# A change to a kernel

A Trainium2 kernel in raw Bass. Each change is traced through the code before it is run; then its result is given, and at the end why.

## The inputs

From the reference program:

~~~python
kernel_name = 'mk_xattn_ffn_d4_seqx_r4_f731e7'
~~~

The reference program's inputs, by name, type and shape:

~~~text
x: float32 [2, 1024, 256]
ctx_1024: float32 [2, 64, 256]
itok_BxS_8_8191: int32 [2, 1024]
itok_BxS2_1_8191: int32 [2, 64]
mask_BxSxS2_if1: int32 [2, 1024, 64]
L0_xattn_w_cq: float32 [256]
L0_xattn_b_cq: float32 []
L0_xattn_w_c: float32 [256]
L0_xattn_b_c: float32 []
L0_xattn_w_q: float32 [256]
L0_xattn_b_q: float32 []
L0_xattn_W_l: float32 [256, 1024]
L0_xattn_b_l: float32 [256]
L0_ffn_wqkv: float32 [2, 256, 1536]
L0_ffn_q_scale: float32 [2, 64]
L0_ffn_k_scale: float32 [2, 64]
L0_ffn_wo: float32 [2, 512, 256]
L0_ffn_ln_g: float32 [2, 256]
L0_ffn_ln_b: float32 [2, 256]
L0_ffn_w1: float32 [2, 256, 1364]
L0_ffn_b1: float32 [2, 1364]
L0_ffn_w2: float32 [2, 682, 256]
L0_ffn_b2: float32 [2, 256]
L1_ffn_w_router: float32 [8, 256]
L1_ffn_w_gate: float32 [512, 256]
L1_ffn_w_down: float32 [8, 256, 512]
L2_xattn_w_q: float32 [256, 256]
L2_xattn_b_q: float32 [256]
L2_xattn_w_k: float32 [256, 256]
L2_xattn_b_k: float32 [256]
L2_xattn_w_v: float32 [256, 256]
L2_xattn_b_v: float32 [256]
L2_xattn_w_o: float32 [256, 256]
L2_xattn_b_o: float32 [256]
L2_ffn_clip_x: float32 [1]
L2_ffn_clip_down: float32 [1]
L2_ffn_w_gate: float32 [704, 256]
L2_ffn_w_up: float32 [704, 256]
L2_ffn_w_down: float32 [256, 704]
L3_xattn_W_q: float32 [256, 256]
L3_xattn_W_k: float32 [256, 256]
L3_xattn_W_v: float32 [256, 256]
L3_xattn_W_o: float32 [256, 256]
L3_ffn_gate_w: float32 [256, 8]
L3_ffn_w1: float32 [8, 256, 512]
L3_ffn_w2: float32 [8, 512, 256]
~~~

## The kernel

This version passes the check below. Parts that the changes do not touch are left out, as marked.

~~~python
from contextlib import ExitStack
import numpy as np
import concourse.bass as bass
from concourse import mybir
ALU = mybir.AluOpType
ACT = mybir.ActivationFunctionType
AX = mybir.AxisListType
F32 = mybir.dt.float32
BF16 = mybir.dt.bfloat16
I32 = mybir.dt.int32
U32 = mybir.dt.uint32
P = 128
BATCH, SEQ, D = 2, 1024, 256
CTX = 64
# ... lines 15 to 18 left out
MASKED = -1e30
# ... lines 20 to 22 left out
        self.sem, self.base, self.per = sem, LIFT, 0
# ... lines 24 to 26 left out
    def at(self, turn, k=1):
        return turn * self.per + (self.base + k)
    def before(self, turn, k=1):
# ... lines 30 to 34 left out
        self.sem = sem
    def begin(self, engine):
        self.engine, self.n = engine, 0
        engine.sem_clear(self.sem)
    def link(self, instruction):
        self.n += 1
        instruction.then_inc(self.sem, 1)
        self.engine.wait_ge(self.sem, self.n)
# ... lines 43 to 56 left out
        self.cT_psum = new("cT_psum")
        self.c_ready = new("c_ready")
        self.cT_ready = new("cT_ready")
        self.prep_psum = new("prep_psum")
        self.c_kept = new("c_kept")
        self.scores_psum = new("scores_psum")
        self.max_ready = new("max_ready")
        self.probs_ready = new("probs_ready")
# ... lines 65 to 75 left out
        self.sums_psum = new("sums_psum")
# ... lines 77 to 108 left out
        self.logits_psum = new("logits_psum")
        self.routed = new("routed")
        self.placed = new("placed")
# ... lines 112 to 122 left out
        self.hidden_psum = new("hidden_psum")
        self.gate_done = new("gate_done")
        self.hidden_ready = new("hidden_ready")
        self.bias_added = new("bias_added")
        self.ones_set = new("ones_set")
# ... lines 128 to 140 left out
def build(nc, dram, out):
    with ExitStack() as ctx:
        def sem(name):
            return ctx.enter_context(nc.semaphore(name))
# ... lines 145 to 193 left out
def begin(per, *signals):
    for n in signals:
        n.each(per)
# ... lines 197 to 291 left out
        self.given, self.loaded, self.all = given, e.dma_sem(f"{stage}_loaded"), 16 * len(given)
# ... lines 293 to 348 left out
def l0_xattn(e, given, x_loaded, ffn):
    nc, s, d, ps = e.nc, e.s, e.dram, e.ps
    with ExitStack() as ctx:
# ... lines 352 to 384 left out
        C_BANK, SCORES, MIX, MIX_T, OUT, PROBS_T = 0, 1, 2, 4, 5, 7
# ... lines 386 to 393 left out
        with nc.Block(no_gpsimd_drain=True) as block:
# ... lines 395 to 408 left out
            def _(pe):
# ... lines 410 to 415 left out
                def transposes(it):
                    pe.wait_ge(s.c_ready.sem, s.c_ready.at(it))
                    pe.wait_ge(s.cT_ready.sem, s.cT_ready.before(it))
# ... lines 419 to 421 left out
                    mm.then_inc(s.cT_psum.sem, 1)
                def scores(it):
                    pe.wait_ge(s.cT_ready.sem, s.cT_ready.at(it))
                    pe.wait_ge(s.probs_ready.sem, s.probs_ready.before(it, 2))
                    pe.matmul(ps[SCORES][:, 0:BATCH * CTX], e.ones[:], q_bias[:], start=True, stop=False, skip_group_check=True)
                    for b in range(BATCH):
                        own = slice(b * CTX, (b + 1) * CTX)
# ... lines 429 to 440 left out
                def mix(it):
                    pe.wait_ge(s.probsT_ready.sem, s.probsT_ready.at(it))
                    pe.wait_ge(s.mix_ready.sem, s.mix_ready.before(it))
                    for b in range(BATCH):
                        own = slice(b * CTX, (b + 1) * CTX)
# ... lines 446 to 455 left out
                def project(it):
                    pe.wait_ge(s.x_done.sem, s.x_done.before(it))
                    for b in range(BATCH):
                        own = slice(b * CTX, (b + 1) * CTX)
# ... lines 460 to 465 left out
                def first(one, two, three):
# ... lines 467 to 469 left out
                    pe.wait_ge(s.ones_set.sem, s.ones_set.at(0))
# ... lines 471 to 493 left out
            def _(act_):
                def copy_c(it):
                    act_.wait_ge(s.cT_psum.sem, s.cT_psum.at(it))
                    act_.wait_ge(s.scores_psum.sem, s.scores_psum.before(it))
                    act_.wait_ge(s.cT_kept.sem, s.cT_kept.before(it))
                    nc.scalar.copy(e.cT[:].rearrange("p b c n -> p (b c n)"), ps[C_BANK]).then_inc(s.cT_ready.sem, 1)
                def exp(it):
                    act_.wait_ge(s.max_ready.sem, s.max_ready.at(it))
                    act_.wait_ge(s.probsT_psum.sem, s.probsT_psum.before(it))
                    for b in range(BATCH):
                        nc.scalar.activation(a[:, b, :], ps[SCORES][:, b * CTX:(b + 1) * CTX], ACT.Exp,
                                             bias=nmax[:, bass.ds(it + b * TILES, 1)],
                                             accum_out=a_sum[:, bass.ds(it + b * TILES, 1)]).then_inc(s.probs_ready.sem, 1)
# ... lines 507 to 536 left out
            def _(v):
                def normal(it):
                    v.wait_ge(s.cT_psum.sem, s.cT_psum.before(it))
# ... lines 540 to 544 left out
                    c.then_inc(s.c_ready.sem, 1)
                def maxima(it):
                    v.wait_ge(s.scores_psum.sem, s.scores_psum.at(it))
                    v.tensor_reduce(nmax[:].rearrange("p (b t) -> p b t", b=BATCH)[:, :, bass.ds(it, 1)],
                                    ps[SCORES][:, 0:BATCH * CTX].rearrange("p (b n) -> p b n", b=BATCH), AX.X, ALU.max, negate=True)\
                     .then_inc(s.max_ready.sem, 1)
                def divide(it):
                    v.wait_ge(s.probs_ready.sem, s.probs_ready.at(it, 2))
                    dve.link(v.reciprocal(a_rec[:].unsqueeze(2), a_sum[:].rearrange("p (b t) -> p b t", b=BATCH)[:, :, it:it + 1]))
                    v.tensor_tensor(a[:], a[:], a_rec[:].unsqueeze(2).broadcast_to((P, BATCH, CTX)), ALU.mult).then_inc(s.scaled.sem, 1)
# ... lines 555 to 568 left out
                def queries():
# ... lines 570 to 575 left out
                    v.wait_ge(s.prep_psum.sem, s.prep_psum.at(0))
# ... lines 577 to 609 left out
            def _(p):
                pool.begin(p)
                p.memset(e.ones[:], 1.0).then_inc(s.ones_set.sem, 1)
                pool.link(p.memset(e.neg_half[:], -0.5))
                group_stats_pool(e, p, 0)
                for it in range(TILES):
                    p.wait_ge(s.c_ready.sem, s.c_ready.at(it))
# ... lines 617 to 619 left out
                    p.wait_ge(s.cT_ready.sem, s.cT_ready.at(it))
# ... lines 621 to 634 left out
        with nc.Block(no_gpsimd_drain=True) as block:
            @block.vector
            def _(v):
                dve.begin(v)
                v.tensor_reduce(top[:], nmax[:].rearrange("p (b t) -> p b t", b=BATCH), AX.X, ALU.min, negate=True)\
                 .then_inc(s.max_ready.sem, 1)
                turned_maximum_dve(e, v, gtop[:], gtop_row[:], BATCH, 2)
                v.tensor_scalar(ngtop[:], ps[2][:, P:P + BATCH], -1.0, None, ALU.mult).then_inc(s.max_ready.sem, 1)
                v.wait_ge(s.sums_psum.sem, s.sums_psum.at(0, 1))
                v.tensor_copy(weighted[:], ps[1][:, 0:D]).then_inc(s.mix_ready.sem, 1)
                dve.link(v.reciprocal(rden[:], ps[0][:, 0:BATCH]))
                v.wait_ge(s.sums_psum.sem, s.sums_psum.at(0, 2))
# ... lines 647 to 653 left out
            def _(act_):
                act_.wait_ge(s.max_ready.sem, s.max_ready.at(0, 2))
# ... lines 656 to 658 left out
                ex.then_inc(s.probs_ready.sem, 1)
# ... lines 660 to 669 left out
            def _(pe):
                pe.wait_ge(s.cT_kept.sem, s.cT_kept.base)
                turned_maximum_pe(e, pe, top[:], gtop_row[:], BATCH, 2)
                pe.wait_ge(s.probs_ready.sem, s.probs_ready.at(0))
# ... lines 674 to 680 left out
                mm.then_inc(s.sums_psum.sem, 1)
                pe.wait_ge(s.mix_ready.sem, s.mix_ready.at(0))
                for ch in range(DCH):
                    for b in range(BATCH):
                        own = slice(b * P // BATCH, (b + 1) * P // BATCH)
                        mm = pe.matmul(ps[3 + b][:, ch:ch + 1], weighted[own, ch * P:(ch + 1) * P], e.ones[own, 0:1],
                                       start=ch == 0, stop=True, skip_group_check=True)
                mm.then_inc(s.sums_psum.sem, 1)
        for n in (s.allreduce, s.maxima_turned, s.maximum_spread, s.probs_ready, s.sums_psum, s.max_ready, s.mix_ready):
            n.close()
HEADS, DH = 8, 64
# ... lines 692 to 703 left out
    for at, first, n in ((0, 0, FULL), (FULL, HID, FULL), (2 * FULL, FULL, LAST), (2 * FULL + GATES_AT, HID + FULL, LAST)):
# ... lines 705 to 714 left out
class AttentionEnd:
# ... lines 716 to 730 left out
    def add(self, v, t):
        e, dve, own = self.e, self.e.chain["dve"], self.e.x[:, t::TILES, :]
# ... lines 733 to 740 left out
        v.tensor_tensor(e.mean_var[:, t::TILES, :], e.mean_var[:, t::TILES, :],
                        e.zero_eps[:].unsqueeze(1).broadcast_to((P, BATCH, 2)), ALU.add).then_inc(self.added.sem, 1)
# ... lines 743 to 748 left out
def l0_ffn(e, ffn):
    nc, s, d, ps = e.nc, e.s, e.dram, e.psum
    dve, act, pool = (e.chain[n] for n in ("dve", "act", "pool"))
    with ExitStack() as ctx:
# ... lines 753 to 800 left out
        before = AttentionEnd(e, ffn)
# ... lines 802 to 838 left out
        with nc.Block(no_gpsimd_drain=True) as block:
# ... lines 840 to 850 left out
            def _(p):
# ... lines 852 to 865 left out
                def widened(m):
                    p.wait_ge(s.rden_ready.sem, s.rden_ready.at(m.turn, m.k))
                    p.wait_ge(s.mixT_psum.sem, s.mixT_psum.at(m.turn, m.k - 1))
                    p.tensor_tensor(rden_wide[:].rearrange("p (h x) -> p h x", x=DH), rden[:, m.b, :].unsqueeze(2).broadcast_to((P, HEADS, DH)),
                                    e.ones[:, 0:1].unsqueeze(2).broadcast_to((P, HEADS, DH)), ALU.mult).then_inc(s.rden_wide.sem, 1)
# ... lines 871 to 914 left out
            def _(pe):
# ... lines 916 to 938 left out
                def scores(m):
                    pe.wait_ge(s.qT_ready.sem, s.qT_ready.at(m.turn, m.k))
                    pe.wait_ge(s.kT_ready.sem, s.kT_ready.at(m.turn, m.k))
                    for g in range(2):
                        if g == 1:
                            pe.wait_ge(s.h2T_ready.sem, s.h2T_ready.at(m.turn, m.k - 1))
                        for half in range(2):
                            for n in range(2):
                                own, j = slice(n * DH, (n + 1) * DH), 2 * g + half
# ... lines 948 to 951 left out
                def probs_transposed(m):
                    for j in range(4):
                        pe.wait_ge(s.probs_ready.sem, s.probs_ready.at(m.turn, 4 * (m.k - 1) + j + 1))
# ... lines 955 to 1081 left out
            def _(a):
# ... lines 1083 to 1114 left out
                def probs(m):
                    for slot in range(HEADS):
# ... lines 1117 to 1120 left out
                        if slot % 2:
                            ex.then_inc(s.probs_ready.sem, 1)
# ... lines 1123 to 1184 left out
            def _(v):
# ... lines 1186 to 1237 left out
                def maxima(m):
# ... lines 1239 to 1242 left out
                    v.wait_ge(s.probs_ready.sem, s.probs_ready.at(m.turn, 4 * (m.k - 2)))
# ... lines 1244 to 1247 left out
                    for j in range(4):
# ... lines 1249 to 1252 left out
                        for half in range(2):
                            slot = 2 * j + half
                            low = v.tensor_tensor_reduce(work[:, m.b, slot, :], ps[:, SCORES + j, half * 2 * P:(half + 1) * 2 * P], mask,
                                                         scale[:, m.b, slot:slot + 1], HUGE, ALU.add, ALU.min, accum_out=bias[:, m.b, slot:slot + 1])
                        low.then_inc(s.bias_ready.sem, 1)
# ... lines 1258 to 1260 left out
                def reciprocals(m):
                    v.wait_ge(s.probs_ready.sem, s.probs_ready.at(m.turn, 4 * m.k))
# ... lines 1263 to 1293 left out
                def gated(m, pair):
# ... lines 1295 to 1297 left out
                    for j in (2 * pair, 2 * pair + 1):
                        col, of = 2 * DCH + j, 2 * (j % 2) * P
                        own = units(j)
# ... lines 1301 to 1393 left out
        end(turns, *four, s.scores_psum, s.probs_ready, s.probsT_psum, s.bias_ready, s.pT_act, s.pT_dve, s.hid_psum, s.gate_ready, s.ff_ready)
# ... lines 1395 to 1403 left out
CHOICES = 2
ITEMS = ALL_TILES * CHOICES
WIDTH = 3
CAPACITY_TILES = -(-CAPACITY // P)
DROPPING_TILES = EXPERTS * CAPACITY_TILES
# ... lines 1409 to 1411 left out
def expert_constants():
    rows = [np.arange(MAX_TILES + 1) * P, np.arange(P) - (P - 1), np.arange(ITEMS) + 1, np.arange(EXPERTS) * CAPACITY_TILES * P]
    at = np.cumsum([0] + [len(r) for r in rows])
    return np.concatenate(rows), [slice(int(a), int(b)) for a, b in zip(at[:-1], at[1:])]
class Moe(Ahead):
    def __init__(self, e, ctx, stage, router, *weights):
# ... lines 1418 to 1420 left out
        self.const = sb("constants", [P, len(expert_constants()[0])])
        self.p_col = sb("p_col", [P, 1])
        self.tri32 = sb("tri32", [P, P])
        self.weights = [sb(n, shape) for n, shape, _ in weights]
        super().__init__(e, stage, [(self.router[:, :, 0:EXPERTS], router), (self.number, "expert_number"), (self.const, "expert_constants"),
                                    (self.p_col, "p_col"), (self.tri32, "tri")] + [(w, of) for w, (_, _, of) in zip(self.weights, weights)])
PAIRS = ALL_TILES // 2
class Plan:
    def __init__(self, e, ctx, stage, n_tiles, row_width):
        sb = memory(e, ctx, stage)
        self.c_all = sb("c_all", [P, ALL_TILES, D])
        self.weights = sb("weights", [P, ITEMS])
        self.token = sb("token", [P, n_tiles], U32)
        self.to_pair = sb("to_pair", [P, n_tiles], U32)
        self.rows = sb("rows", [P, n_tiles, row_width])
        self.expert_of = sb("expert_of", [P, n_tiles], I32)
        self.table = e.nc.dram_tensor(f"{stage}_table", (ALL_TILES * P, row_width), F32).ap()
        self.pairs = e.nc.dram_tensor(f"{stage}_pairs", (P * ITEMS, D), F32).ap()
        self.in_pairs = self.pairs.rearrange("(p i) d -> p i d", i=ITEMS)
        self.table_kept = e.dma_sem(f"{stage}_table_kept")
        self.cleared = e.dma_sem(f"{stage}_cleared")
# ... lines 1442 to 1447 stand in the diff
        sb = memory(e, ctx, stage)
        E8 = EXPERTS
        every = (P, ALL_TILES, E8)
        self.cT = sb("cT", [P, ALL_TILES, DCH, P])
        self.chosen = sb("chosen", every, BF16)
        self.hots = sb("hots", [P, ALL_TILES, CHOICES, E8])
        self.comb = sb("comb", every)
        self.number = sb("expert_number", [P, E8])
        if spare:
            for_rows, for_scan, for_values = spare
            self.in_row = for_rows[:, 0:ITEMS * P].rearrange("p (i n) -> p i n", n=P)
            self.scan = for_scan[:].rearrange("p (n t x) -> p n t x", n=2, x=E8)
            self.values = for_values[:].rearrange("p (c t x) -> p c t x", c=CHOICES, x=E8)
        else:
            self.in_row = sb("in_row", [P, ITEMS, P], BF16)
# ... lines 1463 to 1474 left out
        self.slot = sb("slot", [P, ITEMS])
        self.in_tile = sb("in_tile", [P, ITEMS, n_tiles], BF16)
        self.high = sb("high", [P, ITEMS])
        self.low = sb("low", [P, ITEMS])
        self.place = sb("place", [P, ITEMS, 2, n_tiles], BF16)
        self.of_slot = sb("of_slot", [P, 2, n_tiles])
        self.tile = sb("tile", [P, n_tiles])
        self.empty = sb("empty", [P, n_tiles])
        self.pair_f = sb("pair_f", [P, n_tiles])
        if not self.dropping:
# ... lines 1485 to 1487 left out
            self.past = sb("past", [P, n_tiles, E8])
            self.expert_f = sb("expert_f", [P, n_tiles])
# ... lines 1490 to 1493 left out
    def logits(self, pe, t, place):
        e = self.e
        for ch in range(DCH):
            mm = pe.matmul(e.ps[self.LOGITS][:, place * EXPERTS:place * EXPERTS + P], self.cT[:, t, ch, :], self.given.router[:, ch, :],
                           start=ch == 0, stop=ch == DCH - 1, skip_group_check=True)
        return mm
    def sums(self, pe):
        e, s, n8 = self.e, self.e.s, ALL_TILES * EXPERTS
        pe.wait_ge(s.routed.sem, s.routed.at(0))
        pe.matmul(e.ps[self.SUMS][:, 0:n8], self.tri[:], flat(self.chosen[:]), start=True, stop=True, skip_group_check=True)
        pe.matmul(e.ps[self.SUMS][:, n8:2 * n8], self.ones_bf[:], flat(self.chosen[:]), start=True, stop=True, skip_group_check=True)\
          .then_inc(s.sums_psum.sem, 1)
# ... lines 1506 to 1516 stand in the diff
        of = self.values[:, 0, :, :] if self.dropping else self.pair[:, 1, :]
        e.nc.scalar.activation(of, of, ACT.Exp).then_inc(s.probs_ready.sem, 1)
    def assign(self, v, dve, turn):
        s, ps, given, E8, n8 = self.e.s, self.e.ps, self.given, EXPERTS, ALL_TILES * EXPERTS
        every = (P, ALL_TILES, E8)
        _, (of_p, to_p, of_item, of_base) = expert_constants()
        by_expert = lambda a: a.unsqueeze(2).broadcast_to(every)
        numbers = self.number[:].unsqueeze(1).broadcast_to(every)
        v.wait_ge(s.logits_psum.sem, s.logits_psum.at(0))
# ... lines 1526 to 1528 left out
        if self.dropping:
            dve.link(v.tensor_reduce(self.top[:, 0, :], self.values[:, 0, :, :], AX.X, ALU.max))
            v.tensor_tensor(self.values[:, 0, :, :], self.values[:, 0, :, :], by_expert(self.top[:, 0, :]), ALU.subtract).then_inc(s.max_ready.sem, 1)
            v.wait_ge(s.probs_ready.sem, s.probs_ready.at(turn))
# ... lines 1533 to 1535 left out
        for c in range(CHOICES):
            dve.link(v.tensor_reduce(self.top[:, c, :], self.values[:, c, :, :], AX.X, ALU.max))
            dve.link(v.tensor_tensor(self.equal[:], self.values[:, c, :, :], by_expert(self.top[:, c, :]), ALU.is_equal))
            dve.link(v.tensor_tensor(self.equal[:], self.equal[:], numbers, ALU.mult))
            dve.link(v.tensor_reduce(self.index[:], self.equal[:], AX.X, ALU.min))
            dve.link(v.tensor_tensor(self.hots[:, :, c, :], numbers, by_expert(self.index[:]), ALU.is_equal))
            if c == 0:
                dve.link(v.scalar_tensor_tensor(self.values[:, 1, :, :], self.hots[:, :, 0, :], MASKED, self.values[:, 0, :, :], ALU.mult, ALU.add))
        v.tensor_tensor(self.chosen[:], self.hots[:, :, 0, :], self.hots[:, :, 1, :], ALU.add).then_inc(s.routed.sem, 1)
        if self.dropping:
            v.wait_ge(s.routed.sem, s.routed.at(0))
            dve.link(v.tensor_tensor(self.comb[:], self.values[:, 0, :, :], self.chosen[:], ALU.mult))
        else:
            v.tensor_tensor(self.pair[:, 1, :], self.top[:, 1, :], self.top[:, 0, :], ALU.subtract).then_inc(s.max_ready.sem, 1)
            v.wait_ge(s.probs_ready.sem, s.probs_ready.at(turn))
# ... lines 1551 to 1556 left out
        v.wait_ge(s.sums_psum.sem, s.sums_psum.at(0))
        dve.link(v.tensor_copy(flat(self.scan[:, 0, :, :]), ps[self.SUMS][:, n8:2 * n8]))
        step, at = 1, 0
# ... lines 1560 to 1566 left out
        by_item = lambda a: a.unsqueeze(2).broadcast_to((P, ALL_TILES, CHOICES, E8))
        if self.dropping:
# ... lines 1569 to 1572 left out
            dve.link(v.tensor_tensor(self.comb[:], self.comb[:], self.weight[:].unsqueeze(2).broadcast_to((P, ALL_TILES, E8)), ALU.mult))
            dve.link(v.tensor_tensor(self.scan[:, 0, :, :], self.rank[:], self.const[:, of_base].unsqueeze(1).broadcast_to((P, ALL_TILES, E8)), ALU.add))
            dve.link(v.scalar_tensor_tensor(self.rank[:], self.rank[:], float(CAPACITY), self.scan[:, 0, :, :], ALU.is_le, ALU.mult))
        else:
            dve.link(v.tensor_tensor(self.filled[:], count.unsqueeze(2).broadcast_to((P, E8, ALL_TILES)),
                                     self.const[:, of_p][:, 0:ALL_TILES].unsqueeze(1).broadcast_to((P, E8, ALL_TILES)), ALU.is_gt))
# ... lines 1579 to 1587 left out
            dve.link(v.tensor_tensor(self.rank[:], self.rank[:], self.base[:].unsqueeze(1).broadcast_to((P, ALL_TILES, E8)), ALU.add))
            dve.link(v.tensor_scalar(self.ends[:, 1 - at, :], self.ends[:, at, :], float(P), None, ALU.mult))
            dve.link(v.tensor_tensor(self.past[:], self.const[:, of_p][:, 0:self.n_tiles].unsqueeze(2).broadcast_to((P, self.n_tiles, E8)),
                                     self.ends[:, 1 - at, :].unsqueeze(1).broadcast_to((P, self.n_tiles, E8)), ALU.is_ge))
            dve.link(v.tensor_reduce(self.expert_f[:], self.past[:], AX.X, ALU.add))
            v.tensor_scalar(self.plan.expert_of[:], self.expert_f[:], float(E8 - 1), None, ALU.min)
        dve.link(v.tensor_tensor(self.prod[:], self.hots[:], by_item(self.rank[:]), ALU.mult))
        dve.link(v.tensor_reduce(self.slot[:].rearrange("p (t c) -> p t c", c=CHOICES), self.prod[:], AX.X, ALU.add))
        dve.link(v.tensor_scalar(self.high[:], self.slot[:], 1.0 / P, (P - 1) / 2.0 / P, ALU.mult, ALU.add))
# ... lines 1597 to 1610 stand in the diff
        dve.link(v.tensor_copy(flat(self.of_slot[:]), ps[self.PLACES][:, 0:2 * self.n_tiles]))
        dve.link(v.tensor_scalar(self.tile[:], self.of_slot[:, 1, :], 1.0 / CHOICES, -0.75, ALU.mult, ALU.add))
        dve.link(v.tensor_scalar(self.tile[:], self.tile[:], MAGIC, None, ALU.add))
        dve.link(v.tensor_scalar(self.tile[:], self.tile[:], -MAGIC, 0.0, ALU.add, ALU.max))
        v.scalar_tensor_tensor(self.plan.token[:], self.tile[:], float(P), self.of_slot[:, 0, :], ALU.mult, ALU.add)
        v.tensor_scalar(self.empty[:], self.of_slot[:, 1, :], 0.0, 2.0 * P * ITEMS, ALU.is_equal, ALU.mult)
        dve.link(v.scalar_tensor_tensor(self.pair_f[:], self.of_slot[:, 0, :], float(ITEMS), self.of_slot[:, 1, :], ALU.mult, ALU.add))
        v.scalar_tensor_tensor(self.plan.to_pair[:], self.pair_f[:], -1.0, self.empty[:], ALU.add, ALU.max)
def route(e, ctx, stage, given, plan, n_tiles, spare):
    nc, s, ps = e.nc, e.s, e.ps
    dve = e.chain["dve"]
    routing = Routing(e, ctx, stage, given, plan, n_tiles, False, spare)
    c_all, cT = plan.c_all, routing.cT
# ... lines 1624 to 1631 stand in the diff
            for g in range(PAIRS):
                sp.wait_ge(s.c_ready.sem, s.c_ready.at(0, 2 * g + 2))
                sp.dma_start(table_rows[:, 2 * g:2 * g + 2, :], c_all[:, 2 * g:2 * g + 2, :]).then_inc(plan.table_kept, 16)
# ... lines 1635 to 1644 stand in the diff
                for n in range(2):
                    for ch in range(DCH):
                        at = n * D + ch * P
                        mm = pe.transpose(ps[g % 2][:, at:at + P], c_all[:, 2 * g + n, ch * P:(ch + 1) * P], e.ident[:])
                mm.then_inc(s.cT_psum.sem, 1)
            def logits(g):
                pe.wait_ge(s.cT_ready.sem, s.cT_ready.at(0, g + 1))
                for t in (2 * g, 2 * g + 1):
                    mm = routing.logits(pe, t, t)
# ... lines 1654 to 1658 left out
            logits(PAIRS - 1).then_inc(s.logits_psum.sem, 1)
            routing.sums(pe)
            routing.places(pe)
        @block.scalar
        def _(act_):
            for g in range(PAIRS):
                act_.wait_ge(s.cT_psum.sem, s.cT_psum.at(0, g + 1))
                nc.scalar.copy(cT[:, 2 * g:2 * g + 2, :, :].rearrange("p t c k -> p (t c k)"), ps[g % 2]).then_inc(s.cT_ready.sem, 1)
            routing.exponents(act_, 0)
        @block.vector
        def _(v):
            dve.begin(v)
            v.wait_ge(s.ln_rstd.sem, s.ln_rstd.base)
            for t in range(ALL_TILES):
                v.tensor_scalar(c_all[:, t, :], e.x[:, t, :], e.mean_var[:, t, 0:1], e.rstd[:, t:t + 1], ALU.subtract, ALU.mult)\
                 .then_inc(s.c_ready.sem, 1)
            v.wait_ge(given.loaded, given.all)
            routing.constants(v, dve)
            routing.assign(v, dve, 0)
    end(1, s.c_ready, s.cT_psum, s.cT_ready, s.ones_set, s.logits_psum, s.probs_ready, s.routed, s.sums_psum, s.placed, s.prep_psum, s.max_ready)
def by_pair(buf):
    return buf.rearrange("p (b t) d -> p t b d", b=BATCH)
class PlainAttention:
    C_T, SCORES, MIX, PROBS_T = 0, 1, 2, 4
# ... lines 1683 to 1694 left out
    def begin(self):
        s = self.e.s
        begin(1, s.norm_ready, s.yT_psum, s.hT_ready, s.scores_psum, s.max_ready, s.probs_ready, s.probsT_psum, s.probsT_ready, s.mix_psum,
              s.ln_var, s.ln_rstd, s.mask_ready, s.bias_ready)
# ... lines 1699 to 1711 left out
    def scores(self, pe, n):
        e, s, both = self.e, self.e.s, BATCH * CTX
        pe.wait_ge(s.hT_ready.sem, s.hT_ready.at(n))
        pe.wait_ge(s.probs_ready.sem, s.probs_ready.at(n - 1))
        if n == 0:
            pe.wait_ge(s.mask_ready.sem, s.mask_ready.at(0))
            for b in range(BATCH):
                own = slice(b * both + b * CTX, b * both + (b + 1) * CTX)
# ... lines 1720 to 1725 left out
    def probs_transposed(self, pe, n):
        e, s = self.e, self.e.s
        pe.wait_ge(s.probs_ready.sem, s.probs_ready.at(n))
        pe.wait_ge(s.probsT_ready.sem, s.probsT_ready.at(n - 1))
        pe.transpose(e.ps[self.PROBS_T][:, 0:P], self.a[:, n % 2, :, :].rearrange("p b c -> p (b c)"), e.ident[:]).then_inc(s.probsT_psum.sem, 1)
    def mix(self, pe, n):
# ... lines 1732 to 1734 left out
        for b in range(BATCH):
            own = slice(b * CTX, (b + 1) * CTX)
# ... lines 1737 to 1750 left out
    def exp(self, act_, n):
        e, s = self.e, self.e.s
        act_.wait_ge(s.max_ready.sem, s.max_ready.at(n))
# ... lines 1754 to 1759 left out
        ex.then_inc(s.probs_ready.sem, 1)
# ... lines 1761 to 1771 left out
    def maxima(self, v, n):
        e, s = self.e, self.e.s
        v.wait_ge(s.scores_psum.sem, s.scores_psum.at(n))
        v.wait_ge(s.probs_ready.sem, s.probs_ready.at(n - 2))
        wide = (BATCH + 1) * CTX
        v.tensor_reduce(self.nmax[:, n % 2, :], e.ps[self.SCORES][:, 0:BATCH * wide].rearrange("p (b c) -> p b c", b=BATCH)[:, :, 0:CTX],
                        AX.X, ALU.max, negate=True).then_inc(s.max_ready.sem, 1)
    def reciprocals(self, v, dve, n):
        s = self.e.s
        v.wait_ge(s.probs_ready.sem, s.probs_ready.at(n))
# ... lines 1782 to 1796 left out
    def rstd(self, p, pool, n):
# ... lines 1798 to 1801 left out
        p.tensor_tensor(by_pair(e.rstd[:].unsqueeze(2))[:, n, :, 0], var, e.neg_half[:, 0:BATCH], ALU.pow).then_inc(s.ln_rstd.sem, 1)
def attend_and_route(e, ctx, given, plan, *following):
# ... lines 1804 to 1806 left out
    routing = Routing(e, ctx, "l1_route", given, plan, DROPPING_TILES, True)
    routing.LOGITS = 6
    c_all, cT, rows = plan.c_all, routing.cT, plan.rows
    attention = PlainAttention(e, ctx, c_all, cT)
    C_T = 5
    HIDDEN = (7, attention.C_T, attention.SCORES, attention.MIX, C_T)
    EARLY = {6: 0, 8: 1, 9: 2, 10: 3, 12: 4}
    UP_TO_SUMS = 7
# ... lines 1815 to 1822 stand in the diff
            sp.wait_ge(e.loaded, attention.causal_loaded)
            load(e, sp, *given.given[:-1])
# ... lines 1825 to 1831 stand in the diff
                  .then_inc(plan.cleared, 16)
            for g in range(PAIRS):
                sp.wait_ge(s.hidden_ready.sem, s.hidden_ready.at(2 * g + 1))
                sp.dma_start(table_rows[:, g, :, :], by_pair(rows[:, 0:ALL_TILES, :])[:, g, :, :]).then_inc(plan.table_kept, 16)
        @block.gpsimd
        def _(p):
            pool.begin(p)
            p.memset(given.router[:, :, EXPERTS:], 0.0)
# ... lines 1840 to 1845 stand in the diff
                pe.wait_ge(s.c_ready.sem, s.c_ready.at(n))
                pe.wait_ge(s.cT_ready.sem, s.cT_ready.at(n - 1))
                for b in range(BATCH):
                    for ch in range(DCH):
                        at = b * D + ch * P
                        mm = pe.transpose(ps[C_T][:, at:at + P], c_all[:, n + b * TILES, ch * P:(ch + 1) * P], e.ident[:])
                mm.then_inc(s.cT_psum.sem, 1)
            def logits(n):
# ... lines 1854 to 1860 stand in the diff
            def hidden(h):
                if h >= len(HIDDEN):
                    pe.wait_ge(s.hidden_ready.sem, s.hidden_ready.at(h - len(HIDDEN)))
                elif h == 1:
                    pe.wait_ge(s.hT_ready.sem, s.hT_ready.at(TILES - 1))
                elif h == 2:
                    pe.wait_ge(s.probs_ready.sem, s.probs_ready.at(TILES - 1))
                elif h == 3:
                    pe.wait_ge(s.ln_var.sem, s.ln_var.at(TILES - 1))
                elif h == 4:
                    pe.wait_ge(s.cT_ready.sem, s.cT_ready.at(TILES - 1))
                for ch in range(DCH):
                    mm = pe.matmul(ps[HIDDEN[h % len(HIDDEN)]], cT[:, tile_at(h), ch, :], w_gate[:, ch, :], start=ch == 0, stop=ch == DCH - 1)
                mm.then_inc(s.hidden_psum.sem, 1)
            for n in range(TILES + 5):
# ... lines 1876 to 1885 left out
                if n == TILES + 4:
                    of_logits.then_inc(s.logits_psum.sem, 1)
# ... lines 1888 to 1893 left out
            routing.sums(pe)
            for h in range(UP_TO_SUMS, ALL_TILES):
                hidden(h)
            routing.places(pe)
        @block.scalar
        def _(act_):
            def copy_cT(n):
                act_.wait_ge(s.cT_psum.sem, s.cT_psum.at(n))
                nc.scalar.copy(by_pair(cT[:].rearrange("p t c k -> p t (c k)"))[:, n, :, :], ps[C_T].rearrange("p (b d) -> p b d", b=BATCH))\
                  .then_inc(s.cT_ready.sem, 1)
# ... lines 1904 to 1916 left out
            for h in range(ALL_TILES):
                act_.wait_ge(s.hidden_psum.sem, s.hidden_psum.at(h))
                nc.scalar.activation(rows[:, tile_at(h), :], ps[HIDDEN[h % len(HIDDEN)]], ACT.Silu).then_inc(s.hidden_ready.sem, 1)
        @block.vector
        def _(v):
            def normal(n):
# ... lines 1923 to 1926 left out
                c.then_inc(s.c_ready.sem, 1)
# ... lines 1928 to 1948 left out
QCH = -(-QI // P)
# ... lines 1950 to 1954 left out
GU_PIECES = 4
# ... lines 1956 to 1973 left out
class Quantiser:
# ... lines 1975 to 1983 left out
    def begin(self):
        s = self.e.s
        begin(1, s.probs_ready, s.ones_set, s.inv_ready, s.scaled, s.clipped, s.prep_ready, s.prep_psum, s.up_w_ready)
# ... lines 1987 to 1990 left out
    def of_piece(self, k, gu, d):
        if k < GU_PIECES:
            own = slice(k * 2 * QCH // GU_PIECES, (k + 1) * 2 * QCH // GU_PIECES)
            return gu[:, own, :]
        return d[:, k - GU_PIECES:k - GU_PIECES + 1, :]
    def constants(self, p):
        p.memset(self.ffn.less_magic[:], -MAGIC)
        p.memset(self.ffn.magic[:], MAGIC).then_inc(self.e.s.ones_set.sem, 1)
    def scales(self, v, dve):
# ... lines 2000 to 2013 left out
        v.wait_ge(s.probs_ready.sem, s.probs_ready.at(0))
# ... lines 2015 to 2017 left out
    def sigmoid(self, act_):
        e, s = self.e, self.e.s
        act_.wait_ge(self.raw.loaded, self.raw.all)
        e.nc.scalar.activation(self.ffn.sig[:], self.raw.clips[:], ACT.Exp, scale=-1.0).then_inc(s.probs_ready.sem, 1)
    def scale(self, act_, k):
        e, s, raw = self.e, self.e.s, self.raw
        if k == 0:
            act_.wait_ge(s.inv_ready.sem, s.inv_ready.at(0))
            act_.wait_ge(s.ones_set.sem, s.ones_set.at(0))
# ... lines 2027 to 2041 left out
    def turn(self, pe, k):
# ... lines 2043 to 2058 left out
        mm.then_inc(s.prep_psum.sem, 1)
    def take(self, v, k):
        e, s, ps, ffn = self.e, self.e.s, self.e.ps, self.ffn
        v.wait_ge(s.prep_psum.sem, s.prep_psum.at(k))
# ... lines 2063 to 2072 left out
def shared_hidden_experts(e, ctx, stage, plan, given, quantiser, diag):
    nc, s, ps = e.nc, e.s, e.ps
    n_tiles, rows, pairs, w_down = DROPPING_TILES, plan.rows, plan.pairs, given.weights[1]
    hT = memory(e, ctx, stage)("hT", [P, 2, MCH, P])
    gathered = [e.dma_sem(f"{stage}_gathered{t}") for t in range(n_tiles)]
# ... lines 2078 to 2080 left out
    DIAGONAL_AT, OF_ONE = (0, 1, 2, 3, 18, 19, 20, 21), ITEMS // 8
# ... lines 2082 to 2084 left out
    with nc.Block(no_gpsimd_drain=True) as block:
        @block.gpsimd
        def _(p):
# ... lines 2088 to 2095 left out
            for t in range(n_tiles):
# ... lines 2097 to 2099 left out
                p.indirect_dma_start(pairs, bass.IndirectOffsetOnAxis(ap=plan.to_pair[:, t:t + 1], axis=0), rows[:, t, 0:D], None,
                                     bounds_check=P * ITEMS - 1, oob_is_err=False).then_inc(scattered, 16)
            p.wait_ge(scattered, 16 * n_tiles)
# ... lines 2103 to 2125 left out
        def _(v):
            dve.begin(v)
            quantiser.scales(v, dve)
            for t in range(n_tiles):
# ... lines 2130 to 2136 left out
                if t in DIAGONAL_AT:
                    at = DIAGONAL_AT.index(t) * OF_ONE
                    own = slice(at, at + OF_ONE)
# ... lines 2140 to 2156 left out
def own_experts(e, ctx, stage, plan, n_tiles, up_weight, down_weight):
# ... lines 2158 to 2174 left out
    with nc.Block(no_gpsimd_drain=True) as block:
        @block.gpsimd
        def _(p):
# ... lines 2178 to 2193 left out
            for t in range(n_tiles):
# ... lines 2195 to 2197 left out
                p.indirect_dma_start(pairs, bass.IndirectOffsetOnAxis(ap=to_pair[:, t:t + 1], axis=0), y[:, j, :], None,
                                     bounds_check=P * ITEMS - 1, oob_is_err=False).then_inc(scattered[j], 16)
# ... lines 2200 to 2390 left out
PARTS = 3
XH, XD = 16, 16
class Xattn(Ahead):
    def __init__(self, e, ctx, name, biased, before=None):
# ... lines 2395 to 2399 left out
        given = [(self.own_head, "own_head")] + [(w, name + n) for w, n in zip(self.matrices, names)]
# ... lines 2401 to 2406 left out
        else:
# ... lines 2408 to 2413 left out
            own = self.c_all[:, 4:, :]
# ... lines 2415 to 2458 left out
    def load_rows(self, sp):
        sp.wait_ge(self.e.s.ones_set.sem, self.e.s.ones_set.at(0))
        sp.wait_ge(self.parts_stored, 3 * 16)
        for at in (0, P // 2):
            for j in range(PARTS):
                own = slice(at + PARTS * j, at + PARTS * (j + 1))
                sp.dma_start(self.query_rows[own].rearrange("i t p -> i (t p)"), self.of_query.rearrange("i t p -> i (t p)")).then_inc(self.rows_loaded, 16)
                sp.dma_start(self.key_rows[own].rearrange("i b h n -> i (b h n)"),
                             self.of_slope[j:j + 1].rearrange("i r n -> i (r n)").broadcast_to((PARTS, BATCH * XH * CTX))).then_inc(self.rows_loaded, 16)
            own = slice(at + PARTS * PARTS, at + PARTS * PARTS + PARTS)
            sp.dma_start(self.key_rows[own].rearrange("i b h n -> i (b h n)"), self.of_key.rearrange("i r n -> i (r n)")).then_inc(self.rows_loaded, 16)
    def products(self, pe):
        e, s, ps = self.e, self.e.s, self.e.ps
        pe.wait_ge(self.loaded, self.all)
        for half in range(2):
# ... lines 2474 to 2476 left out
        mm.then_inc(s.prep_psum.sem, 1)
# ... lines 2478 to 2481 left out
        mm.then_inc(s.prep_psum.sem, 1)
# ... lines 2483 to 2486 left out
    def take_keys(self, v):
        s, dve = self.e.s, self.e.chain["dve"]
        v.wait_ge(s.prep_psum.sem, s.prep_psum.at(0, 1))
# ... lines 2490 to 2495 left out
    def spread_keys(self, v, half):
        s, wide = self.e.s, (P, XH // 4, CTX)
# ... lines 2498 to 2503 left out
    def take_values(self, v, b):
        s = self.e.s
        v.wait_ge(self.e.chain["dve"].sem, self.cleared)
        v.wait_ge(s.prep_psum.sem, s.prep_psum.at(0, 2))
# ... lines 2508 to 2524 left out
def cross_attention(e, name, biased, sink, given, *following, rows=None):
    nc, s, ps = e.nc, e.s, e.ps
    dve, pool = e.chain["dve"], e.chain["pool"]
    with ExitStack() as ctx:
# ... lines 2529 to 2561 left out
        CQ, MO, SCORES, PROBS_T = 0, 1, 2, 6
# ... lines 2563 to 2565 left out
        with nc.Block(no_gpsimd_drain=True) as block:
# ... lines 2567 to 2570 left out
            def _(pe):
                if biased:
                    given.products(pe)
                def transposed(m):
                    pe.wait_ge(s.c_ready.sem, s.c_ready.at(m.it, m.k))
                    pe.wait_ge(s.cT_ready.sem, s.cT_ready.at(m.it, m.k - 1))
# ... lines 2577 to 2579 left out
                    mm.then_inc(s.cT_psum.sem, 1)
                def queries(m):
                    pe.wait_ge(s.cT_ready.sem, s.cT_ready.at(m.it, m.k))
# ... lines 2583 to 2587 left out
                def scores(m):
                    if m.n == 0:
                        pe.wait_ge(s.kT_ready.sem, s.kT_ready.at(0) if biased else s.kT_ready.base)
                        if not biased:
                            pe.wait_ge(given.rows_loaded, 2 * (2 * PARTS + 1) * 16)
                    pe.wait_ge(s.q_ready.sem, s.q_ready.at(m.it, m.k))
                    pe.wait_ge(s.max_ready.sem, s.max_ready.before(m.it, m.k))
# ... lines 2595 to 2640 left out
            def _(act_):
                def normal(m):
# ... lines 2643 to 2645 left out
                    act_.wait_ge(s.cT_psum.sem, s.cT_psum.before(m.it, m.k))
                    nc.scalar.activation(e.cs[:, m.b, :], e.x[:, k, :], ACT.Identity, scale=e.rstd[:, k:k + 1], bias=less_mean[:, k:k + 1])\
                      .then_inc(s.c_ready.sem, 1)
                def copy_c(m):
                    act_.wait_ge(s.cT_psum.sem, s.cT_psum.at(m.it, m.k))
                    act_.wait_ge(s.q_psum.sem, s.q_psum.before(m.it, m.k))
                    nc.scalar.copy(flat(e.cT[:, m.b, :, :]), ps[CQ][:, 0:D]).then_inc(s.cT_ready.sem, 1)
# ... lines 2653 to 2660 left out
                def exp(m):
                    act_.wait_ge(s.max_ready.sem, s.max_ready.at(m.it, m.k))
                    nc.scalar.activation(flat(probs[:, m.b, :, :]), flat(probs[:, m.b, :, :]), ACT.Exp, scale=float(XD) ** -0.5)\
                      .then_inc(s.probs_ready.sem, 1)
# ... lines 2665 to 2688 left out
            def _(v):
# ... lines 2690 to 2703 left out
                def subtract(m):
# ... lines 2705 to 2707 left out
                    v.tensor_tensor(probs[:, m.b, :, :], of, top[:, m.b, :].unsqueeze(2).broadcast_to((P, XH, CTX)), ALU.subtract)\
                     .then_inc(s.max_ready.sem, 1)
                def denominators(m):
                    v.wait_ge(s.probs_ready.sem, s.probs_ready.at(m.it, m.k))
# ... lines 2712 to 2743 left out
            def _(p):
                pool.begin(p)
                def add_bias(m):
                    k = m.it + m.b * TILES
                    p.wait_ge(s.c_ready.sem, s.c_ready.at(m.it, m.k))
# ... lines 2749 to 2777 left out
def l2_ffn(e, ffn, following, rows):
# ... lines 2779 to 2781 left out
    with ExitStack() as ctx:
# ... lines 2783 to 2798 left out
        with nc.Block(no_gpsimd_drain=True) as block:
# ... lines 2800 to 2806 left out
            def _(v):
                dve.begin(v)
                v.wait_ge(s.h_max.sem, s.h_max.base)
                v.tensor_reduce(one[:], rows.amax[:], AX.X, ALU.max).then_inc(s.max_ready.sem, 1)
# ... lines 2811 to 2837 left out
        with nc.Block(no_gpsimd_drain=True) as block:
# ... lines 2839 to 2842 left out
            def _(pe):
                def transposes(m):
                    pe.wait_ge(s.c_ready.sem, s.c_ready.at(m.turn, m.k))
                    pe.wait_ge(s.cT_ready.sem, s.cT_ready.before(m.turn, m.k))
# ... lines 2847 to 2850 left out
                    mm.then_inc(s.cT_psum.sem, 1)
                def hidden(m):
                    pe.wait_ge(s.cT_ready.sem, s.cT_ready.at(m.turn, m.k))
                    for j in range(QCH):
                        pe.wait_ge(s.hidden_ready.sem, s.hidden_ready.at(m.turn, QCH * (m.k - 2) + j + 1))
# ... lines 2856 to 2859 left out
                        mm.then_inc(s.hidden_psum.sem, 1)
# ... lines 2861 to 2868 left out
            def _(act_):
                def copy(m):
                    act_.wait_ge(s.cT_psum.sem, s.cT_psum.at(m.turn, m.k))
                    act_.wait_ge(s.hidden_psum.sem, s.hidden_psum.before(m.turn, QCH * m.k))
                    nc.scalar.copy(xqT[:, m.slot, :, :, :].rearrange("p b c n -> p (b c n)"), ps[m.slot]).then_inc(s.cT_ready.sem, 1)
                def gates(m):
                    for j in range(QCH):
                        act_.wait_ge(s.hidden_psum.sem, s.hidden_psum.at(m.turn, QCH * (m.k - 1) + j + 1))
                        act_.wait_ge(s.hidden_ready.sem, s.hidden_ready.at(m.turn, QCH * (m.k - 2) + j + 1))
# ... lines 2878 to 3078 left out
def rotary():
    one = np.float32
    half = np.arange(0, DH, 2, dtype=one)
# ... lines 3082 to 3090 left out
def laid_out(inp):
# ... lines 3092 to 3120 left out
    own, before, none = np.where(k <= q, 0, MASKED), np.where(k >= q, 0, MASKED), np.full((P, P), MASKED)
# ... lines 3122 to 3164 left out
~~~

## The check

Each version is built for the chip and then run in the instruction-level simulator with its race detector on. The run must end, and the outputs must be finite and agree with the reference within bounds. A version can fail by a data race, a semaphore race, a deadlock, NaN or inf, wrong values, a read of memory that it has not written, or a refusal by the build. The simulator fills memory that was never written with NaN and refuses most reads of bytes that still belong to an earlier tile. The race detector takes semaphore waits and drains, with what follows from them, as order. Queue order serves between TensorE's matmuls and transposes, except in the row-tile case below; on another engine it does not order a compute instruction's write after an earlier compute instruction's read, whatever the distance. It also counts as data races, when nothing orders them, two engines on one PSUM bank and 32-partition quadrant, reads included; two matmuls from different row tiles of one tiling mode into one bank and quadrant; and two Pool instructions in which different Q7 cores both read or both write the same 16 partitions, the cores being counted from each operand's start partition. A wait on an engine's compute instruction covers its earlier compute instructions. Most reads of SBUF or PSUM bytes last written under another tensor's name are refused, padding included.

## Change 1, to the kernel above

~~~diff
--- before.py
+++ after.py
@@ -1442,6 +1442,7 @@
 class Routing:
     LOGITS = 2
     SUMS, PLACES = 3, 4
+    PARTS = 4
     def __init__(self, e, ctx, stage, given, plan, n_tiles, dropping, spare=None):
         self.e, self.given, self.plan, self.n_tiles, self.dropping = e, given, plan, n_tiles, dropping
         self.const = given.const
@@ -1506,11 +1507,18 @@
     def places(self, pe):
         e, s = self.e, self.e.s
         for i in range(ITEMS):
-            if i % (ITEMS // 2) == 0:
-                pe.wait_ge(s.placed.sem, s.placed.at(0, i // (ITEMS // 2) + 1))
+            if i == 0:
+                pe.wait_ge(s.ones_set.sem, s.ones_set.at(0, 2))
+            if i % (ITEMS // self.PARTS) == 0:
+                pe.wait_ge(s.placed.sem, s.placed.at(0, max(i // (ITEMS // self.PARTS), 1) + 2))
             mm = pe.matmul(e.ps[self.PLACES][:, 0:2 * self.n_tiles], self.in_row[:, i, :], self.place[:, i, :, :].rearrange("p c n -> p (c n)"),
                            start=i == 0, stop=i == ITEMS - 1)
         mm.then_inc(s.prep_psum.sem, 1)
+    def item_numbers(self, p):
+        s, of_item = self.e.s, expert_constants()[1][2]
+        p.wait_ge(s.placed.sem, s.placed.at(0, 1))
+        p.tensor_tensor(self.place[:, :, 1, :], self.in_tile[:], self.const[:, of_item].unsqueeze(2).broadcast_to((P, ITEMS, self.n_tiles)), ALU.mult)\
+         .then_inc(s.ones_set.sem, 1)
     def exponents(self, act_, turn):
         e, s = self.e, self.e.s
         act_.wait_ge(s.max_ready.sem, s.max_ready.at(turn))
@@ -1597,14 +1605,17 @@
         dve.link(v.tensor_scalar(self.high[:], self.high[:], MAGIC, None, ALU.add))
         dve.link(v.tensor_scalar(self.high[:], self.high[:], -MAGIC, float(P), ALU.add, ALU.mult))
         v.scalar_tensor_tensor(self.low[:], self.high[:], -1.0, self.slot[:], ALU.mult, ALU.add)
-        dve.link(v.tensor_tensor(self.in_tile[:], self.high[:].unsqueeze(2).broadcast_to((P, ITEMS, self.n_tiles)),
-                                 self.const[:, of_p][:, 1:self.n_tiles + 1].unsqueeze(1).broadcast_to((P, ITEMS, self.n_tiles)), ALU.is_equal))
-        v.tensor_scalar(self.place[:, :, 0, :], self.in_tile[:], given.p_col[:], None, ALU.mult)
-        v.tensor_tensor(self.place[:, :, 1, :], self.in_tile[:], self.const[:, of_item].unsqueeze(2).broadcast_to((P, ITEMS, self.n_tiles)), ALU.mult)
-        for half in range(2):
-            own = slice(half * ITEMS // 2, (half + 1) * ITEMS // 2)
-            v.tensor_tensor(self.in_row[:, own, :], self.low[:, own].unsqueeze(2).broadcast_to((P, ITEMS // 2, P)),
-                            self.const[:, to_p].unsqueeze(1).broadcast_to((P, ITEMS // 2, P)), ALU.is_equal).then_inc(s.placed.sem, 1)
+        v.tensor_tensor(self.in_tile[:], self.high[:].unsqueeze(2).broadcast_to((P, ITEMS, self.n_tiles)),
+                        self.const[:, of_p][:, 1:self.n_tiles + 1].unsqueeze(1).broadcast_to((P, ITEMS, self.n_tiles)), ALU.is_equal)\
+         .then_inc(s.placed.sem, 1)
+        v.wait_ge(s.placed.sem, s.placed.at(0, 1))
+        wide = ITEMS // self.PARTS
+        for part in range(self.PARTS):
+            own = slice(part * wide, (part + 1) * wide)
+            if part == 1:
+                v.tensor_scalar(self.place[:, :, 0, :], self.in_tile[:], given.p_col[:], None, ALU.mult)
+            v.tensor_tensor(self.in_row[:, own, :], self.low[:, own].unsqueeze(2).broadcast_to((P, wide, P)),
+                            self.const[:, to_p].unsqueeze(1).broadcast_to((P, wide, P)), ALU.is_equal).then_inc(s.placed.sem, 1)
         dve.link(v.tensor_tensor(self.prod[:], self.hots[:], by_item(self.comb[:]), ALU.mult))
         v.tensor_reduce(self.plan.weights[:].rearrange("p (t c) -> p t c", c=CHOICES), self.prod[:], AX.X, ALU.add)
         v.wait_ge(s.prep_psum.sem, s.prep_psum.at(0))
@@ -1624,8 +1635,9 @@
     table_rows = plan.table.rearrange("(t p) d -> p t d", p=P)
     begin(ALL_TILES, s.c_ready)
     begin(PAIRS, s.cT_psum, s.cT_ready)
-    begin(1, s.ones_set, s.logits_psum, s.max_ready, s.probs_ready, s.routed, s.sums_psum, s.prep_psum)
-    begin(2, s.placed)
+    begin(1, s.logits_psum, s.max_ready, s.probs_ready, s.routed, s.sums_psum, s.prep_psum)
+    begin(1 + routing.PARTS, s.placed)
+    begin(2, s.ones_set)
     with nc.Block(no_gpsimd_drain=True) as block:
         @block.sync
         def _(sp):
@@ -1635,10 +1647,11 @@
         @block.gpsimd
         def _(p):
             p.memset(given.router[:, :, EXPERTS:], 0.0).then_inc(s.ones_set.sem, 1)
+            routing.item_numbers(p)
         @block.tensor
         def _(pe):
             pe.wait_ge(given.loaded, given.all)
-            pe.wait_ge(s.ones_set.sem, s.ones_set.at(0))
+            pe.wait_ge(s.ones_set.sem, s.ones_set.at(0, 1))
             def transposes(g):
                 pe.wait_ge(s.c_ready.sem, s.c_ready.at(0, 2 * g + 2))
                 pe.wait_ge(s.cT_ready.sem, s.cT_ready.at(0, g - 1))
@@ -1815,8 +1828,9 @@
     tile_at = lambda h: h // BATCH + h % BATCH * TILES
     table_rows = by_pair(plan.table.rearrange("(t p) d -> p t d", p=P))
     attention.begin()
-    begin(1, s.c_ready, s.cT_psum, s.cT_ready, s.hidden_psum, s.hidden_ready, s.ones_set, s.logits_psum, s.routed, s.sums_psum, s.prep_psum)
-    begin(2, s.placed)
+    begin(1, s.c_ready, s.cT_psum, s.cT_ready, s.hidden_psum, s.hidden_ready, s.logits_psum, s.routed, s.sums_psum, s.prep_psum)
+    begin(1 + routing.PARTS, s.placed)
+    begin(2, s.ones_set)
     with nc.Block(no_gpsimd_drain=True) as block:
         @block.sync
         def _(sp):
@@ -1825,7 +1839,7 @@
             down, of_down = given.given[-1]
             sp.dma_start(down[:], e.dram[of_down]).then_inc(given.loaded, 16)
             load_ahead(e, sp, *following)
-            sp.wait_ge(s.ones_set.sem, s.ones_set.at(0))
+            sp.wait_ge(s.ones_set.sem, s.ones_set.at(0, 1))
             for g in range(GROUPS):
                 sp.dma_start(plan.in_pairs[:, g * ITEMS // GROUPS:(g + 1) * ITEMS // GROUPS, :],
                              rows[:, ALL_TILES:ALL_TILES + ITEMS // (2 * GROUPS), :].rearrange("p t (a d) -> p (t a) d", d=D))\
@@ -1840,6 +1854,7 @@
             p.memset(rows[:, ALL_TILES:ALL_TILES + ITEMS // (2 * GROUPS), :], 0.0).then_inc(s.ones_set.sem, 1)
             for n in range(TILES):
                 attention.rstd(p, pool, n)
+            routing.item_numbers(p)
         @block.tensor
         def _(pe):
             def transposes(n):
@@ -1854,7 +1869,7 @@
                 pe.wait_ge(s.cT_ready.sem, s.cT_ready.at(n))
                 if n == 0:
                     pe.wait_ge(e.loaded, e.loads)
-                    pe.wait_ge(s.ones_set.sem, s.ones_set.at(0))
+                    pe.wait_ge(s.ones_set.sem, s.ones_set.at(0, 1))
                 for b in range(BATCH):
                     mm = routing.logits(pe, n + b * TILES, n * BATCH + b)
                 return mm
~~~

### Trace

1. Hunks in order.
- `PARTS = 4` becomes a class attribute of `Routing`.
- `places` gains a wait on `ones_set` at k=2, and waits on `placed` at quarters rather than halves.
- The new `item_numbers(p)` waits for `placed` at k=1, writes `place[:, :, 1, :]` on Pool and increments `ones_set`.
- In `assign`, `in_tile` loses its `dve.link`, increments `placed` instead and is followed by a wait on it. `in_row` is written in four parts, with `place[:, :, 0, :]` before part 1. The vector write of `place[:, :, 1, :]` is removed.
- `route` sets `placed` to 5 per turn and `ones_set` to 2, calls `item_numbers` after the memset, and its first PE wait names k=1.
- `attend_and_route` has the same counts, with SP and PE waits at k=1 and `item_numbers` after the `rstd` loop.

2. Names. `self.PARTS` and `routing.PARTS` resolve to the class attribute 4. The module's later `PARTS = 3` is not consulted, since every new use is through the object. In both functions `routing = Routing(...)` stands before `begin(1 + routing.PARTS, s.placed)`. `expert_constants()[1][2]` is the third slice; `assign` unpacks `(of_p, to_p, of_item, of_base)`, so index 2 is `of_item`, of length `ITEMS`.

3. Counts. ALL_TILES is 2*1024/128 = 16 and ITEMS is 32, so `wide` is 8. Increments of `placed` are `in_tile` -> 1, part 0 -> 2, part 1 -> 3, part 2 -> 4, part 3 -> 5. The total of 5 equals `1 + routing.PARTS`. Increments of `ones_set` are memset -> 1 and item numbers -> 2, equal to `begin(2, s.ones_set)`. The old `begin(1)` shows that one increment existed before in each function. An `end` that advances by `per` therefore stays consistent; the body of `end` is left out.

4. PE waits in `places`, run by hand. At i=0 it waits for `ones_set` 2, then `placed` at max(0,1)+2 = 3. At i=8, max(1,1)+2 = 3. At i=16 it is 4, and at i=24 it is 5. Matmuls 0 to 7 read part 0 of `in_row` (increment 2) and 8 to 15 read part 1 (increment 3). Matmuls 16 to 23 read part 2 (4), and 24 to 31 read part 3 (5). Every read is covered.

5. Does the first matmul see both halves of `place`? Half 0 is written by the `tensor_scalar` issued just before part 1, and a wait on an engine's compute instruction covers its earlier compute instructions, so `placed` at 3 covers it. Half 1 is the Pool product, covered by `ones_set` at 2. The first wait asking for 3, not 2, is what makes half 0 safe.

6. Vector chain after the lost link. `low` is written without a link, then `in_tile`, which increments `placed`; next comes `v.wait_ge(s.placed.sem, s.placed.at(0, 1))`. That wait covers `in_tile` and the earlier `low`. The readers of both, `place` half 0 and `in_row`, stand after it. The Trainium skill's VectorE page warns that the pipeline drain does not make a same-engine read after write safe, so a wait is needed here, and it is present. `in_tile` reads `high`, whose last write is still linked. The later `prod` write follows a linked reduction that read it. `dve.n` simply grows by one less, and `link` waits for its own count.

7. Pool's operands. It reads `in_tile` after `placed` reached 1. It reads `const`, filled by DMA, without its own wait on `given.loaded`. Is that ordered? In `route`, the vector engine executes `v.wait_ge(given.loaded, given.all)` before `assign`, and the `placed` increment comes after it, so the order carries over. In the other function the vector wait that covers `const` is left out, but `assign` reads `const` on the vector engine (`of_base`, `of_p`) before `in_tile`, so Pool stands behind the same order.

8. Concurrent access. While Pool runs, the vector engine reads `in_tile` (both read), writes `in_row`, and writes `place[:, :, 0, :]`. In `[P, ITEMS, 2, n_tiles]` BF16, half 0 and half 1 of each item are adjacent runs of n_tiles elements, interleaved but disjoint in bytes. Could the operands overlap through the spare buffers? `place` and `in_tile` come from `sb(...)` of their own; only `in_row`, `scan` and `values` are aliased, and Pool touches none of these.

9. Pool legality. The operands are SBUF, the broadcast is a step of 0, and the product is at most 32, exact in BF16. `widened` already uses a broadcast `tensor_tensor` with `ALU.mult` on Pool. No PSUM is touched, which the Trainium skill's PSUM page forbids to GpSimd. All operands start at partition 0 over 128 partitions, so each Q7 core handles its own 16, and neighbouring Pool instructions (the memset, `rstd`) touch other bytes.

10. Semaphore race on `ones_set`? PE and SP wait at k=1. The second increment needs `placed` 1, hence the vector engine past `logits_psum`, hence PE logits, which wait for `ones_set` at k=1. So increment 1 precedes increment 2 by a chain of waits, and no waiter for 1 can be released by 2 alone. The wait for 2 needs both. On `placed`, the vector wait for 1 stands before parts 0 to 3 are issued, and those four increments come from one engine in order.

11. Deadlock? Pool waits on vector `in_tile`; that needs `sums_psum`, which PE produces before `places`. PE then waits on Pool and on the parts, none of which wait for `prep_psum`; the vector engine waits for that only after part 3. In the attention function `item_numbers` follows every `rstd`, so attention does not stand behind it. The remaining `hidden(h)` calls before `places` wait on ACT, not on Pool. No cycle appears.

12. Block end with `no_gpsimd_drain=True`. Is a late Pool read or write possible when the buffers are reused? PE waits for Pool's increment before the first `places` matmul, `prep_psum` follows, and the vector engine waits for `prep_psum`. Pool's work is complete by then.

13. No fault was found. The riskiest access is PE's first read of `place`, now written by two engines; it is closed by `pe.wait_ge(s.ones_set.sem, s.ones_set.at(0, 2))` together with the `+ 2` in the `placed` wait. What remains open is the unseen `end` and any left-out use of `ones_set`. The version is expected to pass.

Verdict before the run: it passes the check (chance of passing: 88 in 100).

### Result

The version passed the check. It also gave the right result on a Trainium2 chip.

## Why change 1 passed

A near version failed with a data race:

~~~text
RaceCondition: Single-core race (core 0)
READ(l1_route_low) without proper synchronization with prior op WRITE(l1_route_low) which is DVE instruction #1904, but this READ is only synchronized with DVE instructions through #1903.
Prior Instruction I-7881 : DVE TensorScalarPtr wait:S[dve_order]>=77 out=[dt.float32@l1_route_low_set:[[32, 128], [1, 32]]] in=[dt.float32@l1_route_high_set:[[32, 128], [1, 32]], -1, dt.float32@l1_route_slot_set:[[32, 128], [1, 32]]] op0=AluOpType.mult reverse0=False op1=AluOpType.add reverse1=False apply_transpose=False is_tensor_scalar_addr=False is_scalar_tensor_tensor=True is_tensor_tensor_scan=False negate_second_output=False 
[cut]
~~~

From that version to this one:

~~~diff
--- before.py
+++ after.py
@@ -1609,9 +1609,9 @@
                         self.const[:, of_p][:, 1:self.n_tiles + 1].unsqueeze(1).broadcast_to((P, ITEMS, self.n_tiles)), ALU.is_equal)\
          .then_inc(s.placed.sem, 1)
+        v.wait_ge(s.placed.sem, s.placed.at(0, 1))
         wide = ITEMS // self.PARTS
         for part in range(self.PARTS):
             own = slice(part * wide, (part + 1) * wide)
             if part == 1:
-                v.wait_ge(s.placed.sem, s.placed.at(0, 1))
                 v.tensor_scalar(self.place[:, :, 0, :], self.in_tile[:], given.p_col[:], None, ALU.mult)
             v.tensor_tensor(self.in_row[:, own, :], self.low[:, own].unsqueeze(2).broadcast_to((P, wide, P)),
~~~

The easiest place to break was the vector chain where `dve.link` was taken off the `in_tile` write. That link had also covered the unlinked `low` write just before it, and part 0 of `in_row` reads `low`. Now `in_tile` increments `placed`, and `v.wait_ge(s.placed.sem, s.placed.at(0, 1))` stands before the loop. By the check's rule that a wait on an instruction covers its earlier ones, it orders both `low` and `in_tile` before all four parts and before half 0 of `place`.

The near version had that same wait only inside `if part == 1:`. Its message names the `l1_route_low` write as DVE instruction #1904 and says the read is synchronized only through #1903. The write printed, `in=[...high..., -1, ...slot...]`, is the `low` instruction. The reader is cut off and is likely part 0's `in_row`, the first reader of `low` in the printed lines.

The deciding rule comes from the message and from the Trainium skill's VectorE page: the pipeline drain does not make a same-engine read after write safe. In the kernel before the change, the linked `in_tile` gave that protection.

The trace in hindsight. The forecast was right. Step 6 decided it: it names the wait after `in_tile`, says that it covers "the earlier `low`", and sees that a wait is needed there. Step 13 ranked PE's read of `place` as riskiest instead; the near version shows that the vector's own read of `low` was the fragile one. Step 7 rested partly on left-out lines: in the attention function the vector wait on `e.loaded`, which covers `const` there, is not printed, and the printed `of_p` reads in the dropping case begin with `in_tile` itself. Steps 3 and 13 left the unseen `end` open. The pass settles these doubts for the check, and the chip run gave the right result.

To carry over. When a link is removed from one vector instruction, list the unlinked writes before it that it also covered, and check that the replacing wait stands before the first reader of each, not only before the reader of the instruction's own output.
